# Attention stage: PSUM banks re-divided between score tiles and transposed probabilities, with a new bank-index function for the transposes

A Trainium2 kernel in raw Bass, reviewed for correctness before it was run.

## The reference

~~~python
import numpy as np
import jax
import jax.numpy as jnp
def _softmax(x, axis=-1):
    return jax.nn.softmax(x, axis=axis)
def _gelu(x):
    return jax.nn.gelu(x, approximate=True)
def _silu(x):
    return jax.nn.silu(x)
def _sigmoid(x):
    return jax.nn.sigmoid(x)
def _layernorm(x, axis=-1, eps=1e-05):
    m = jnp.mean(x, axis=axis, keepdims=True)
    v = jnp.var(x, axis=axis, keepdims=True)
    return (x - m) / jnp.sqrt(v + eps)
def _scatter_add(tgt, idx, src, axis=0):
    return tgt.at[idx].add(src)
def _segment_sum(src, seg, n):
    return jax.ops.segment_sum(src, seg, n)
kernel_name = 'mk_cond_seq_d2_seqx_r2_3e1bd3'
def setup_inputs(seed: int=0):
    np.random.seed(seed)
    _w = jnp.asarray
    def _rec_inputs():
        import jax
        import jax.numpy as jnp
        _rk = jax.random.key(seed)
        x = -0.0005207 + 1.001 * jax.random.normal(jax.random.fold_in(_rk, 1), (16, 512, 512), jnp.float32)
        _lenS = 512 - jax.random.randint(jax.random.fold_in(_rk, 7), (16,), 0, max(1, 512 // 4) + 1, jnp.int32)
        _lenS2 = 512 - jax.random.randint(jax.random.fold_in(_rk, 8), (16,), 0, max(1, 512 // 4) + 1, jnp.int32)
        itok_B_34_63 = jax.random.randint(jax.random.fold_in(_rk, 12), (16,), 34, 64, jnp.int32)
        fside_Bx16xSxS_0 = -1.47943e-05 + 1.00017 * jax.random.normal(jax.random.fold_in(_rk, 13), (16, 16, 512, 512), jnp.float32)
        condB_theta = jax.random.uniform(jax.random.fold_in(_rk, 14), (16,), jnp.float32, 0.0, 0.983423)
        condB_phi = jax.random.uniform(jax.random.fold_in(_rk, 15), (16,), jnp.float32, 0.0, 0.961312)
        _validS = jnp.arange(512)[None, :] < _lenS[:, None]
        _validS2 = jnp.arange(512)[None, :] < _lenS2[:, None]
        _causal = jnp.tril(jnp.ones((512, 512), dtype=bool))
        mask_Bx1xSxS_bk0 = jnp.logical_not(jnp.broadcast_to(_validS[:, None, None, :], (16, 1, 512, 512)))
        return (x, itok_B_34_63, fside_Bx16xSxS_0, condB_theta, condB_phi, mask_Bx1xSxS_bk0)
    x, itok_B_34_63, fside_Bx16xSxS_0, condB_theta, condB_phi, mask_Bx1xSxS_bk0 = _rec_inputs()
    def _L0_cond_setup():
        import jax, jax.numpy as jnp
        import numpy as np
        import math
        D_MODEL = 512
        N_HEAD = 16
        HEAD_DIM = D_MODEL // N_HEAD
        D_FF = 2048
        NUM_STEPS = 100.0
        RESCALE = 4000.0
        EPS = 1e-05
        def _sin_emb(t):
            half = D_MODEL // 2
            x = t.astype(jnp.float32) / NUM_STEPS * RESCALE
            freqs = jnp.exp(jnp.arange(half, dtype=jnp.float32) * (-math.log(10000.0) / (half - 1)))
            e = x[:, None] * freqs[None, :]
            return jnp.concatenate([jnp.sin(e), jnp.cos(e)], axis=-1)
        def _ln(x):
            m = jnp.mean(x, axis=-1, keepdims=True)
            v = jnp.var(x, axis=-1, keepdims=True)
            return (x - m) / jnp.sqrt(v + EPS)
        def _gelu2(x):
            return x * jax.nn.sigmoid(1.702 * x)
        key = jax.random.key(seed)
        ks = jax.random.split(key, 24)
        B, S, D, F = (4, 256, D_MODEL, D_FF)
        std = 0.02
        inp = {'src': jax.random.normal(ks[0], (B, S, D), dtype=jnp.float32), 'src_mask': jax.random.randint(ks[1], (B, 1, S, S), 0, 2).astype(bool), 'timestep': jax.random.randint(ks[2], (B,), 0, 100, dtype=jnp.int32), 'attention_bias': jax.random.normal(ks[3], (B, N_HEAD, S, S), dtype=jnp.float32), 'W_ada': jax.random.normal(ks[4], (D, 2 * D), dtype=jnp.float32) * std, 'b_ada': jnp.zeros((2 * D,), dtype=jnp.float32), 'Wq': jax.random.normal(ks[5], (D, D), dtype=jnp.float32) * std, 'bq': jnp.zeros((D,), dtype=jnp.float32), 'Wk': jax.random.normal(ks[6], (D, D), dtype=jnp.float32) * std, 'bk': jnp.zeros((D,), dtype=jnp.float32), 'Wv': jax.random.normal(ks[7], (D, D), dtype=jnp.float32) * std, 'bv': jnp.zeros((D,), dtype=jnp.float32), 'Wo': jax.random.normal(ks[8], (D, D), dtype=jnp.float32) * std, 'bo': jnp.zeros((D,), dtype=jnp.float32), 'W1': jax.random.normal(ks[9], (D, F), dtype=jnp.float32) * std, 'b1': jnp.zeros((F,), dtype=jnp.float32), 'W2': jax.random.normal(ks[10], (F, D), dtype=jnp.float32) * std, 'b2': jnp.zeros((D,), dtype=jnp.float32), 'g2': jnp.ones((D,), dtype=jnp.float32), 'beta2': jnp.zeros((D,), dtype=jnp.float32)}
        return inp
    _L0_cond_all = _L0_cond_setup()
    _L0_cond_in = {k: v for k, v in _L0_cond_all.items() if k in ('W_ada', 'b_ada', 'Wq', 'bq', 'Wk', 'bk', 'Wv', 'bv', 'Wo', 'bo', 'W1', 'b1', 'W2', 'b2', 'g2', 'beta2')}
    del _L0_cond_all
    def _L1_cond_setup():
        import jax, jax.numpy as jnp
        import numpy as np
        key = jax.random.key(seed)
        k1, k2, k3 = jax.random.split(key, 3)
        B, N, D = (16, 2048, 512)
        embeddings = jax.random.normal(k1, (B, N, D), dtype=jnp.float32)
        theta = jax.random.uniform(k2, (B,), dtype=jnp.float32)
        phi = jax.random.uniform(k3, (B,), dtype=jnp.float32)
        return {'embeddings': embeddings, 'theta': theta, 'phi': phi}
    _L1_cond_all = _L1_cond_setup()
    _L1_cond_in = {k: v for k, v in _L1_cond_all.items() if k in ()}
    del _L1_cond_all
    return {'x': x, 'itok_B_34_63': itok_B_34_63, 'fside_Bx16xSxS_0': fside_Bx16xSxS_0, 'condB_theta': condB_theta, 'condB_phi': condB_phi, 'mask_Bx1xSxS_bk0': mask_Bx1xSxS_bk0, 'L0_cond_W_ada': _L0_cond_in['W_ada'], 'L0_cond_b_ada': _L0_cond_in['b_ada'], 'L0_cond_Wq': _L0_cond_in['Wq'], 'L0_cond_bq': _L0_cond_in['bq'], 'L0_cond_Wk': _L0_cond_in['Wk'], 'L0_cond_bk': _L0_cond_in['bk'], 'L0_cond_Wv': _L0_cond_in['Wv'], 'L0_cond_bv': _L0_cond_in['bv'], 'L0_cond_Wo': _L0_cond_in['Wo'], 'L0_cond_bo': _L0_cond_in['bo'], 'L0_cond_W1': _L0_cond_in['W1'], 'L0_cond_b1': _L0_cond_in['b1'], 'L0_cond_W2': _L0_cond_in['W2'], 'L0_cond_b2': _L0_cond_in['b2'], 'L0_cond_g2': _L0_cond_in['g2'], 'L0_cond_beta2': _L0_cond_in['beta2']}
def reference(x, itok_B_34_63, fside_Bx16xSxS_0, condB_theta, condB_phi, mask_Bx1xSxS_bk0, L0_cond_W_ada, L0_cond_b_ada, L0_cond_Wq, L0_cond_bq, L0_cond_Wk, L0_cond_bk, L0_cond_Wv, L0_cond_bv, L0_cond_Wo, L0_cond_bo, L0_cond_W1, L0_cond_b1, L0_cond_W2, L0_cond_b2, L0_cond_g2, L0_cond_beta2):
    import jax
    import jax.numpy as jnp
    def _L0_cond_ref(src, src_mask, timestep, attention_bias, W_ada, b_ada, Wq, bq, Wk, bk, Wv, bv, Wo, bo, W1, b1, W2, b2, g2, beta2):
        import jax, jax.numpy as jnp
        import numpy as np
        import math
        D_MODEL = 512
        N_HEAD = 16
        HEAD_DIM = D_MODEL // N_HEAD
        D_FF = 2048
        NUM_STEPS = 100.0
        RESCALE = 4000.0
        EPS = 1e-05
        def _sin_emb(t):
            half = D_MODEL // 2
            x = t.astype(jnp.float32) / NUM_STEPS * RESCALE
            freqs = jnp.exp(jnp.arange(half, dtype=jnp.float32) * (-math.log(10000.0) / (half - 1)))
            e = x[:, None] * freqs[None, :]
            return jnp.concatenate([jnp.sin(e), jnp.cos(e)], axis=-1)
        def _ln(x):
            m = jnp.mean(x, axis=-1, keepdims=True)
            v = jnp.var(x, axis=-1, keepdims=True)
            return (x - m) / jnp.sqrt(v + EPS)
        def _gelu2(x):
            return x * jax.nn.sigmoid(1.702 * x)
        B, S, D = src.shape
        emb = jax.nn.silu(_sin_emb(timestep)) @ W_ada + b_ada
        scale, shift = jnp.split(emb[:, None, :], 2, axis=-1)
        x = _ln(src) * (1.0 + scale) + shift
        q = (x @ Wq + bq).reshape(B, S, N_HEAD, HEAD_DIM).transpose(0, 2, 1, 3)
        k = (x @ Wk + bk).reshape(B, S, N_HEAD, HEAD_DIM).transpose(0, 2, 1, 3)
        v = (x @ Wv + bv).reshape(B, S, N_HEAD, HEAD_DIM).transpose(0, 2, 1, 3)
        scores = jnp.einsum('bhqd,bhkd->bhqk', q / math.sqrt(HEAD_DIM), k)
        scores = scores + attention_bias
        scores = jnp.where(src_mask, -jnp.inf, scores.astype(jnp.float32))
        probs = jax.nn.softmax(scores, axis=-1).astype(v.dtype)
        ctx = jnp.einsum('bhqk,bhkd->bhqd', probs, v)
        ctx = ctx.transpose(0, 2, 1, 3).reshape(B, S, D)
        x = x + (ctx @ Wo + bo)
        h = _ln(x) * g2 + beta2
        ff = _gelu2(h @ W1 + b1) @ W2 + b2
        return x + ff
    def _L1_cond_ref(embeddings, theta, phi):
        import jax, jax.numpy as jnp
        import numpy as np
        B, N, D = embeddings.shape
        e = embeddings.reshape(B, N, D // 4, 4)
        ct = jnp.cos(theta)[:, None, None]
        st = jnp.sin(theta)[:, None, None]
        cp = jnp.cos(phi)[:, None, None]
        sp = jnp.sin(phi)[:, None, None]
        x0, x1, x2, x3 = (e[..., 0], e[..., 1], e[..., 2], e[..., 3])
        out = jnp.stack([x0 * ct + x1 * st, -x0 * st + x1 * ct, x2 * cp + x3 * sp, -x2 * sp + x3 * cp], axis=-1)
        return out.reshape(B, N, D)
    x = _L0_cond_ref(x, mask_Bx1xSxS_bk0, itok_B_34_63, fside_Bx16xSxS_0, L0_cond_W_ada, L0_cond_b_ada, L0_cond_Wq, L0_cond_bq, L0_cond_Wk, L0_cond_bk, L0_cond_Wv, L0_cond_bv, L0_cond_Wo, L0_cond_bo, L0_cond_W1, L0_cond_b1, L0_cond_W2, L0_cond_b2, L0_cond_g2, L0_cond_beta2)
    x = _L1_cond_ref(x, condB_theta, condB_phi)
    return x
_drawn_inputs = setup_inputs
def setup_inputs(seed=0):
    import zlib
    import numpy as np
    out = dict(_drawn_inputs(seed))
    spreads = {'L0_cond_b_ada': (0.0, 0.1),
     'L0_cond_bq': (0.0, 0.8),
     'L0_cond_bk': (0.0, 0.8),
     'L0_cond_bv': (0.0, 0.1),
     'L0_cond_bo': (0.0, 0.1),
     'L0_cond_b1': (0.0, 0.1),
     'L0_cond_b2': (0.0, 0.1),
     'L0_cond_g2': (1.0, 0.2),
     'L0_cond_beta2': (0.0, 0.36)}
    factors = {'fside_Bx16xSxS_0': 4.512, 'L0_cond_Wq': 8.0, 'L0_cond_Wk': 8.0}
    for name, (base, spread) in spreads.items():
        noise = np.random.default_rng([zlib.crc32(name.encode()), seed]).standard_normal(out[name].shape)
        drawn = base * np.exp(spread * noise) if base else spread * noise
        out[name] = jnp.asarray(drawn.astype(out[name].dtype))
    for name, factor in factors.items():
        out[name] = (out[name] * factor).astype(out[name].dtype)
    return out
~~~

## The kernel before

This version passed the check below.

Parts that the change does not touch are left out, as marked.

~~~python
import math
from contextlib import ExitStack
import numpy as np
import concourse.bass as bass
from concourse import mybir
from concourse.alu_op_type import AluOpType as ALU
F32 = mybir.dt.float32
F32R = mybir.dt.float32r
BF16 = mybir.dt.bfloat16
I32 = mybir.dt.int32
U8 = mybir.dt.uint8
ACT = mybir.ActivationFunctionType
P = 128
EPS = 1e-5
SIGMOID_RATE = 1.702
MASKED = -3.0e38
LOWEST = 3.0e38
ROUND = 12582912.0
TWO_PI_1 = 6.28125
TWO_PI_2 = float(np.float32(round((2 * math.pi - TWO_PI_1) * 2**20) / 2**20))
TWO_PI_3 = 2 * math.pi - TWO_PI_1 - TWO_PI_2
NUM_STEPS, RESCALE = 100.0, 4000.0
# ... lines 23 to 31 left out
def layer_program(nc, x, steps, bias, theta, phi, mask, W_ada, b_ada, Wq, bq, Wk, bk, Wv, bv, Wo, bo,
                  W1, b1, W2, b2, g2, beta2, freqs, out):
    B, S, D = x.shape
    H = bias.shape[1]
    F = W1.shape[1]
    NT, NC = S // P, D // P
    assert (S, D, H, F % P) == (512, 512, 16, 0) and B > 2
    ctx_dram = nc.dram_tensor("context_t", (B, D, S), F32, kind="Internal").ap()
    normal_dram = nc.dram_tensor("normal_rows", (B, S, D), F32, kind="Internal").ap()
    mod_dram = nc.dram_tensor("mod_rows", (B, 2 * D), F32, kind="Internal").ap()
    y_dram = nc.dram_tensor("y_rows_b2", (B, S, D), F32, kind="Internal").ap()
    w1_dram = nc.dram_tensor("w1_parts", (F // P // 2, 7, P, 4 * P), F32, kind="Internal").ap()
    w2_dram = nc.dram_tensor("w2_parts", (F // P, P, 2 * D), F32, kind="Internal").ap()
    with ExitStack() as whole:
        def keep(name, shape, dt=F32):
            return whole.enter_context(nc.sbuf_tensor(name, shape, dt))
        dve_waited, pool_waited = (whole.enter_context(nc.semaphore(n)) for n in ("dve_waited", "pool_waited"))
# ... lines 49 to 59 left out
def setup_block(nc, steps, theta, phi, W_ada, b_ada, W_qkv, b_qkv, freqs, ident, mod, rot, half_pow, WH, WL, bqk,
                load_x, x_in, xn, stats, mean_var, var_eps, rstd, stats_made, stats_done, eps_added, pow_done, normed,
                dve_waited):
    B = steps.shape[0]
    D = W_ada.shape[0]
    NC = D // P
    NE = 2 * NC
    HALF = NC // 2
    QSCALE = 1.0 / math.sqrt(32)
    PI_BELOW = 3.1415925
    with ExitStack() as local:
        def sb(name, shape, dt=F32):
            return local.enter_context(nc.sbuf_tensor(name, shape, dt))
        def sem(name):
            return local.enter_context(nc.semaphore(name))
        wada = sb("wada", [P, NC, 2 * D])
        wst = sb("wst", [P, 3, NC, D])
        NA = HALF + 2
# ... lines 78 to 82 left out
        ti = sb("ti", [P, B], I32)
        tf, tq, tr = (sb(n, [P, B]) for n in ("tf", "tq", "tr"))
        fr = sb("fr", [P, HALF])
        bada = sb("bada", [P, NE])
        bqk_in = sb("bqk_in", [P, 2, NC])
        ps = local.enter_context(nc.psum_tensor("ps_setup", [P, 512], F32))
# ... lines 89 to 91 left out
        with nc.Block() as block:
# ... lines 93 to 123 left out
            def _(dve):
                dve.wait_ge(small_in, 16 * 6)
                dve.tensor_copy(tf[:, :], ti[:, :]).then_inc(made, 1)
                dve.wait_ge(made, 1)
                dve.tensor_scalar(tq[:, :], tf[:, :], 1.0 / NUM_STEPS, None, ALU.mult).then_inc(made, 1)
                dve.wait_ge(made, 2)
                dve.scalar_tensor_tensor(tr[:, :], tq[:, :], -64.0, tf[:, :], ALU.mult, ALU.add).then_inc(made, 1)
                dve.wait_ge(made, 3)
                dve.scalar_tensor_tensor(tr[:, :], tq[:, :], -32.0, tr[:, :], ALU.mult, ALU.add).then_inc(made, 1)
                dve.wait_ge(made, 4)
                dve.scalar_tensor_tensor(tr[:, :], tq[:, :], -4.0, tr[:, :], ALU.mult, ALU.add).then_inc(made, 1)
                dve.wait_ge(made, 5)
                dve.scalar_tensor_tensor(tq[:, :], tr[:, :], 1.0 / NUM_STEPS, tq[:, :], ALU.mult, ALU.add)\
                    .then_inc(made, 1)
                dve.wait_ge(made, 6)
                dve.tensor_scalar(tq[:, :], tq[:, :], RESCALE, None, ALU.mult).then_inc(made, 1)
                dve.wait_ge(made, 7)
                for half in range(2):
                    for c in range(HALF):
                        dve.tensor_scalar(ang[:, half * NA + c, :], tq[:, :], fr[:, c:c + 1], None, ALU.mult)\
                            .then_inc(made, 1)
                dve.wait_ge(made, 11)
# ... lines 146 to 198 left out
            def _(act):
# ... lines 200 to 203 left out
                for n in (1, 0, 2):
# ... lines 205 to 208 left out
                    for c in range(NC):
                        act.activation(WH[n][:, c, :], wst[:, n, c, :], ACT.Copy).then_inc(scaled, 1)
            @block.tensor
            def _(pe):
                pe.wait_ge(wada_in, 16)
                pe.wait_ge(made, 24)
                for o in range(NE):
                    for c in range(NC):
                        e = c if c < HALF else NA + c - HALF
                        mm = pe.matmul(ps[:, o * B:(o + 1) * B], wada[:, c, o * P:(o + 1) * P], silu2[:, e, :],
                                       start=(c == 0), stop=(c == NC - 1))
                mm.then_inc(tab, 1)
def attention_stage(nc, stage, x, steps, bias, theta, phi, mask, W_ada, b_ada, W_qkv, b_qkv, freqs, Wo, bo, bv, ident, mod,
                    rot, half_pow, ctx_dram, normal_dram, mod_dram, dve_waited, pool_waited):
    B, S, D = x.shape
    H = bias.shape[1]
    HD = D // H
    NT = S // P
    NC = D // P
    GH = P // HD
    NG = H // GH
    def sb(name, shape, dt=F32):
        return stage.enter_context(nc.sbuf_tensor(name, shape, dt))
    def sem(name):
        return stage.enter_context(nc.semaphore(name))
    WH = [sb(f"w{n}_hi", [P, NC, D], F32R) for n in "qkv"]
    WL = [sb(f"w{n}_lo", [P, NC, D], F32R) for n in "qkv"]
# ... lines 236 to 255 left out
                load_x, x_in, xn, stats, mean_var, var_eps, rstd, stats_made, stats_done, eps_added, pow_done, normed,
                dve_waited)
    xf = [sb("xf", [P, S]), mask_raw[:, :, :].rearrange("p t k -> p (t k)").bitcast(F32)]
    XH = sb("x_hi", [P, NC, S], F32R)
    XL = sb("x_lo", [P, NC, S], F32R)
    hi = [sb(f"{n}_hi", [P, S], F32R) for n in "qk"]
    lo = [sb(f"{n}_lo", [P, S], F32R) for n in "qk"]
    stacked = [[sb(f"{n}_rows{i}", [3 * HD, GH, S], F32R) for i in range(2)] for n in "qk"]
    VR = 5
    V = sb("v", [P, VR, D])
    prob_first = sb("prob_first", [P, 3, NT // 2, S])
    prob_last = sb("prob_last", [P, 2, NT // 2, S])
    probT = sb("probT", [P, GH, NT, S])
    BR = 5
    biasm = sb("biasm", [P, BR, 2, S])
    maskb = sb("maskb", [P, NT, S], BF16)
    negmax = sb("negmax", [P, 2, NT])
    sums = sb("sums", [P, 2, NT, GH])
    rsum_wide = sb("rsum_wide", [P, NT, GH, HD])
    rsumT = sb("rsumT", [P, S])
    bv_col = sb("bv_col", [P, NC])
    wo, rows, bo_rows = probT[:, 0, :, :], probT[:, 1, 0:2, :], probT[:, 1, 2, :]
    bv_wide = probT[:, 1, 3, 0:NC * B].rearrange("p (c b) -> p c b", b=B)
    def bank(name, n=1):
        t = stage.enter_context(nc.psum_tensor(name, [P, n, 512], F32))
        return t
    NS = 3
    ps_score = bank("ps_score", NS)
    ps_probT = bank("ps_probT", 2)
    ps_ctx = bank("ps_ctx")
    ps_fill = bank("ps_fill", 2)
    rows_in, rows_out = sem("rows_in"), sem("rows_out")
    rows_turned, rows_made, bias_projected = sem("rows_turned"), sem("rows_made"), sem("bias_projected")
    LEAD = 6
    TL = H * NT
    scored = Tally(sem("scored"), TL)
    maxed = Tally(sem("maxed"), TL)
    exped = Tally(sem("exped"), TL)
    turned = Tally(sem("turned"), TL)
    outT_act = Tally(sem("outT_act"), TL // 2)
    outT_dve = Tally(sem("outT_dve"), TL // 2)
    pv_done = Tally(sem("pv_done"), NG * NT)
    masked = Tally(sem("masked"), TL // 2)
    mask_ready = Tally(sem("mask_ready"), 1)
    xt_done = Tally(sem("xt_done"), NC)
    xf_done = Tally(sem("xf_done"), NC)
    xh_done = Tally(sem("xh_done"), NC)
    xl_done = Tally(sem("xl_done"), NC)
    proj_done = Tally(sem("proj_done"), 2 * NG)
    hi_done = Tally(sem("hi_done"), 2 * NG)
    lo_done = Tally(sem("lo_done"), 2 * NG)
    vproj_done = Tally(sem("vproj_done"), NT)
    v_done = Tally(sem("v_done"), NT)
    rsum_done = Tally(sem("rsum_done"), NG)
    wide_done = Tally(sem("wide_done"), NG)
    rt_done = Tally(sem("rt_done"), NG)
    rt_out = Tally(sem("rt_out"), NG)
    ctx_done = Tally(sem("ctx_done"), NG)
    bias_in = [sem(f"bias_in{s}") for s in range(BR)]
# ... lines 315 to 320 left out
    UNITS = 3 * NC
    STACK_K, STACK_Q = (10, 28, 42, 58), (12, 32, 46, 62)
# ... lines 323 to 337 left out
    for first, n, fs in spread:
# ... lines 339 to 342 left out
        for k, unit in enumerate(todo):
            units.setdefault(first + k * n // len(todo), []).append(unit)
    stack_at = {}
    for g in range(2, NG + 2):
        for kind, first in (("k", STACK_K), ("q", STACK_Q)):
            for n in range(3 * GH):
                stack_at.setdefault(first[g - 2] + n // 2, []).append(((kind, g), n // 3, n % 3))
    complete = {f: slot for slot in sorted(units) for f, _ in units[slot]}
    qk_order = [f for f in order if f[0] in "qk"]
    assert len(order) % 2 == 0 and len(qk_order) == 2 * NG
    HI_AT = {("k", 2): 7, ("q", 2): 9, ("k", 3): 25, ("q", 3): 29, ("k", 4): 39, ("q", 4): 43, ("k", 5): 55, ("q", 5): 59}
    OUT_AT = {("x", 0): 31, ("x", 1): 33, ("x", 2): 34, ("x", 3): 36, ("k", 2): 8, ("q", 2): 11, ("v", 2): 13, ("v", 3): 16, ("k", 3): 27, ("q", 3): 30,
              ("k", 4): 41, ("q", 4): 45, ("v", 4): 48, ("k", 5): 57, ("q", 5): 61, ("v", 5): 65}
    NORM_AT, SPLIT_AT = (8, 9, 10, 11), {21: (0,), 22: (1, 2), 23: (3,)}
    STORE_AT, LOAD_AT, MASK_AT = 24, 36, 44
    STATS_AT, AGGR_AT = (43, 47, 50, 59), 62
    ROWS_AT = 50
    START, FIRST, MIDDLE, LAST, END = "start", "first", "middle", "last", "end"
    WHOLE = (FIRST, MIDDLE, LAST)
    AHEAD = (START, FIRST, MIDDLE)
    through = []
    for n in range(TL):
        through.append(("p", n))
        if n % (GH * NT) == NT:
            through.append(("r", n // (GH * NT)))
    place = {what: k for k, what in enumerate(through)}
    assert len(through) % 2 == 0
    def mode_of(b):
        return START if b < 0 else FIRST if b == 0 else MIDDLE if b < B - 1 else LAST
    def runs(mode, f):
        if mode in (FIRST, MIDDLE):
            return True
        ahead = f[0] == "x" or f[1] >= NG
        return ahead if mode == START else (not ahead if mode == LAST else False)
    def slots(mode):
        heads = range(3) if mode == END else range(H)
        return [(j, i) for j in heads for i in range(NT)]
    def completed_at(mode, j, i):
        return [f for f in order if complete[f] == NT * j + i and runs(mode, f)]
    def out_at(mode, b, slot):
        found = [(b - 1, f) for f in order if OUT_AT.get(f) == TL + slot and b >= 0 and runs(mode_of(b - 1), f)]
        return found + [(b, f) for f in order if OUT_AT.get(f) == slot and mode != END and runs(mode, f)]
    def score_tile(mode, b, j, i):
        n = NT * j + i + LEAD
        if n < TL:
            return (b, n // NT, n % NT) if mode in WHOLE else None
        return (b + 1, (n - TL) // NT, n % NT) if mode in AHEAD else None
    def probs(b, j, i):
        return prob_first[:, (H * b + j) % 3, i, :] if i < NT // 2 else prob_last[:, j % 2, i - NT // 2, :]
    def probs_before(b, j, i):
        return divmod(H * b + j - (3 if i < NT // 2 else 2), H)
    def bias_place(b, u):
        k = TL // 2 * b + u
        return k % BR, k // BR + 1
    def copy_out(eng, parity, done, copy, mode, b, j, i):
        if mode in WHOLE and i % 2 == parity:
            turned.wait(eng, b, NT * j + i)
            if j % GH == 0:
                pv_done.wait(eng, b, NT * (j // GH) + i)
            copy(probT[:, j % GH, i, :], ps_probT[:, place["p", NT * j + i] % 2, :]).then_inc(done.sem, 1)
    def group_before(mode, b, g):
        if mode == START or (mode, g) == (FIRST, 0) or (mode == END and g > 0):
            return None
        return (b - 1, NG - 1) if g == 0 else (b, g - 1)
    def group_of(f):
        n = f[1]
        return n // NG, n % NG, n % 2
    def batches(eng, body):
        body(START, -1)
        body(FIRST, 0)
        for b in range(1, B - 1):
            body(MIDDLE, b)
        body(LAST, B - 1)
        body(END, B)
    def rows_event(b, g):
        return (b - 1, 1) if g < 2 else (b, 0)
    def v_event(b, kt):
        return (b - 1, kt + 2) if kt < 2 else (b, kt - 2)
    def wait_rows(eng, mode, b, f):
        kind, n = f
        if mode == START and n == NG:
            return
        prev, pb = (n - 1, b) if n > 2 else (NG + 1, b - 1)
        ahead, g, buf = group_of((kind, prev))
        for rows in (k_rows_in if kind == "k" else q_rows_in)[buf]:
            rows.wait(eng, *rows_event(pb + ahead, g))
    with nc.Block() as block:
        @block.sync
        def _(sp):
            def load_bias(b, u):
# ... lines 433 to 435 left out
                sp.dma_start(biasm[:, s, :, :], src).then_inc(bias_in[s], 16)
            def stack_rows(b, started, f, what, r):
                q = "qk".index(f[0])
                ahead, g, buf = group_of(f)
                if (what, r) == (0, 0):
                    lo_done.wait(sp, b, qk_order.index(f))
                    if not started:
                        old = (b + ahead, g - 2) if g >= 2 else (b + ahead - 1, g + 2)
                        scored.wait(sp, old[0], GH * (old[1] + 1) * NT - 1)
                part = ((hi, hi, lo), (hi, lo, hi))[q][r][q]
                sp.dma_start(stacked[q][buf][HD * r:HD * (r + 1), what, :].bitcast(F32),
                             part[HD * what:HD * (what + 1), :].bitcast(F32))\
                    .then_inc((q_rows_in, k_rows_in)[q][buf][what].sem, 16)
            def body(mode, b):
                if mode == START:
# ... lines 451 to 460 left out
                for j, i in slots(mode):
# ... lines 462 to 489 left out
                    if (j % GH, i) == (2, 0) and before is not None:
                        ctx_done.wait(sp, b, g)
                        cb, cg = before
                        sp.dma_start(ctx_dram[bass.ds(cb, 1), cg * P:(cg + 1) * P, :].rearrange("o p s -> p (o s)"),
                                     rsumT[:, :]).then_inc(ctx_out.sem, 16)
                if mode == START:
                    sp.wait_ge(rows_made, 4)
# ... lines 497 to 522 left out
                    for c in range(NC):
                        split_x(-1, c)
                if mode in WHOLE:
                    mask_in.wait(pool, b - 1, 0)
                    masked.wait(pool, b - 1, TL // 2 - 1)
                    pool.sem_inc(pool_waited, 1)
                    pool.tensor_scalar(maskb[:, :, :], mask_raw[:, :, :].bitcast(U8), MASKED, 1.0, ALU.mult, ALU.mult)\
                        .then_inc(mask_ready.sem, 1)
                    mask_ready.wait(pool, b, 0)
                    for u in range(TL // 2):
                        if u == NORM_AT[0] - 1 and mode != LAST:
                            spread_of(b)
                        if u in NORM_AT and mode != LAST:
                            norm(b, NORM_AT.index(u))
                        for c in SPLIT_AT.get(u, ()):
                            if mode != LAST:
                                split_x(b, c)
                        j, half = u // 2, u % 2
                        s, loads = bias_place(b, u)
                        pool.wait_ge(bias_in[s], 16 * loads)
                        tile = biasm[:, s, :, :]
                        pool.tensor_tensor(tile, tile, maskb[:, 2 * half:2 * half + 2, :], ALU.add).then_inc(masked.sem, 1)
            batches(pool, body)
        @block.tensor
        def _(pe):
            def wait_turn_bank(mode, b, k):
                k -= 2
                while True:
                    if k < 0:
                        mode, b, k = mode_of(b - 1), b - 1, k + len(through)
                    kind, n = through[k]
                    if mode == START or kind == "p" and mode in WHOLE or kind == "r" and group_before(mode, b, n) is not None:
                        break
                    k -= 2
                if kind == "p":
                    (outT_act if n % 2 == 0 else outT_dve).wait(pe, b, n // 2)
                else:
                    rt_out.wait(pe, b, n)
            def wait_bank(mode, b, f):
                k = order.index(f) - 2
                if k < 0 and mode == START or k >= 0 and not runs(mode, order[k]):
                    return
                kind, n = order[k]
                ub = b if k >= 0 else b - 1
                if kind == "x":
                    xf_done.wait(pe, ub, n)
                elif kind == "v":
                    v_done.wait(pe, ub, n - 2)
                else:
                    lo_done.wait(pe, ub, qk_order.index((kind, n)))
            def fill(mode, b, f, unit):
                kind, n = f
                ps = ps_fill[:, order.index(f) % 2, :]
                if unit == 0:
                    wait_bank(mode, b, f)
                if kind == "x":
                    if n == 0:
                        normed.wait(pe, b, NT - 1)
                    for t in range(NT):
                        mm = pe.transpose(ps[:, t * P:(t + 1) * P], xn[:, t, n * P:(n + 1) * P], ident[:, :])
                    mm.then_inc(xt_done.sem, 1)
                    return
                c, part = unit // 3, unit % 3
# ... lines 586 to 588 left out
                else:
# ... lines 590 to 594 left out
                    left, right = (WH, WL, WH)[part][q][:, c, cols], (XH, XH, XL)[part][:, c, :]
                mm = pe.matmul(ps, left, right, start=(unit == 0), stop=(unit == UNITS - 1))
                if unit == UNITS - 1:
                    mm.then_inc(vproj_done.sem if kind == "v" else proj_done.sem, 1)
            def body(mode, b):
                if mode == START:
# ... lines 601 to 606 left out
                    for a in range(2):
                        for c in range(NC):
                            mm = pe.transpose(ps_probT[0:B, a, c * P:(c + 1) * P], mod[:, a, c, :], ident[:, :])
                    mm.then_inc(rows_turned, 1)
                for j, i in slots(mode):
                    g, h = j // GH, j % GH
                    before = group_before(mode, b, g)
                    for kt in ((i - 1, i) if before is not None and h == 0 and i % 2 == 1 else ()):
# ... lines 615 to 621 left out
                        for hh in range(GH):
                            head = GH * pg + hh
                            mm = pe.matmul(ps_ctx[HD * hh:HD * (hh + 1), 0, :], V[:, (NT * pb + kt) % VR, HD * head:HD * (head + 1)],
                                           probT[:, hh, kt, :], start=(kt == 0), stop=(kt == NT - 1),
                                           skip_group_check=True)
                        mm.then_inc(pv_done.sem, 1)
                    t = score_tile(mode, b, j, i)
                    if t is not None:
# ... lines 630 to 632 left out
                        if n >= NS:
                            maxed.wait(pe, sb_, n - NS)
                        else:
                            maxed.wait(pe, sb_ - 1, TL - NS + n)
                        if si == 0:
                            q_rows_in[sg % 2][sj % GH].wait(pe, *rows_event(sb_, sg))
                            k_rows_in[sg % 2][sj % GH].wait(pe, *rows_event(sb_, sg))
                        pe.matmul(ps_score[:, (TL * sb_ + n) % NS, :], stacked[0][sg % 2][:, sj % GH, si * P:(si + 1) * P],
                                  stacked[1][sg % 2][:, sj % GH, :], start=True, stop=True).then_inc(scored.sem, 1)
                    for f, unit in units.get(NT * j + i, []):
                        if mode != END and runs(mode, f):
                            fill(mode, b, f, unit)
                    if mode in WHOLE:
                        if i == 0:
                            exped.wait(pe, b, NT * j + NT - 1)
                        k = place["p", NT * j + i]
                        wait_turn_bank(mode, b, k)
                        for tq in range(NT):
                            mm = pe.transpose(ps_probT[:, k % 2, tq * P:(tq + 1) * P],
                                              probs(b, j, tq)[:, i * P:(i + 1) * P], ident[:, :])
                        mm.then_inc(turned.sem, 1)
                    if h == 1 and i == 0 and before is not None:
                        wide_done.wait(pe, b, g)
                        k = place["r", g]
                        wait_turn_bank(mode, b, k)
                        for tq in range(NT):
                            mm = pe.transpose(ps_probT[:, k % 2, tq * P:(tq + 1) * P],
                                              rsum_wide[:, tq, :, :].rearrange("p h d -> p (h d)"), ident[:, :])
                        mm.then_inc(rt_done.sem, 1)
                if mode == START:
                    pe.wait_ge(rows_in, 16 * 3)
                    pe.wait_ge(rows_made, 3)
                    for c in range(NC):
                        mm = pe.matmul(ps_ctx[0:B, 0, :], bv_wide[:, c, :], wo[:, c, :], start=(c == 0), stop=(c == NC - 1))
                    mm.then_inc(bias_projected, 1)
                    pe.wait_ge(rows_made, 2)
            batches(pe, body)
        @block.scalar
        def _(act):
            def body(mode, b):
                if mode == START:
                    exped.credit(act, TL)
                    outT_act.credit(act, TL // 2)
                    hi_done.credit(act, NG)
                    rt_out.credit(act, NG + 1)
                    wide_done.credit(act, NG + 1)
                for j, i in slots(mode):
                    g, h = j // GH, j % GH
                    slot = NT * j + i
                    if mode == FIRST and slot == NT:
                        act.wait_ge(rows_out, 16)
                    copy_out(act, 0, outT_act, lambda o, ps: act.activation(o, ps, ACT.Copy), mode, b, j, i)
                    if h == 1 and i == 1 and group_before(mode, b, g) is not None:
                        rt_done.wait(act, b, g)
                        ctx_out.wait(act, b if g else b - 1, g - 1 if g else NG - 1)
                        act.activation(rsumT[:, :], ps_probT[:, place["r", g] % 2, :], ACT.Copy).then_inc(rt_out.sem, 1)
                    before = group_before(mode, b, g)
                    if (h, i) == (0, 2) and before is not None:
                        rsum_done.wait(act, b, g)
                        rt_done.wait(act, b - 1 if g == 0 else b, NG - 1 if g == 0 else g - 1)
                        act.activation(rsum_wide[:, :, :, :],
                                       sums[:, before[1] % 2, :, :].unsqueeze(3).broadcast_to([P, NT, GH, HD]), ACT.Copy)\
                            .then_inc(wide_done.sem, 1)
                    if mode != END:
                        for kind, n in [f for f in completed_at(mode, j, i) if f[0] == "x"]:
                            xt_done.wait(act, b, n)
                            if n == 0 and mode != START:
                                proj_done.wait(act, b, NG - 1)
                                vproj_done.wait(act, b, 1)
                            act.activation(XH[:, n, :], ps_fill[:, order.index((kind, n)) % 2, :], ACT.Identity,
                                           bias=mod[:, 1, n, b + 1:b + 2], scale=mod[:, 0, n, b + 1:b + 2])\
                                .then_inc(xh_done.sem, 1)
                    t = score_tile(mode, b, j, i)
                    if t is not None:
                        tb, tj, ti = t
                        maxed.wait(act, tb, NT * tj + ti)
                        e = act.activation(probs(tb, tj, ti), probs(tb, tj, ti), ACT.Exp,
                                           bias=negmax[:, tj % 2, ti:ti + 1], scale=-1.0,
                                           accum_out=sums[:, (tj // GH) % 2, ti, tj % GH:tj % GH + 1])
                        e.then_inc(exped.sem, 1)
                    if mode != END:
                        for f in [f for f in order if HI_AT.get(f) == slot and runs(mode, f)]:
# ... lines 715 to 723 left out
        def _(dve):
# ... lines 725 to 735 left out
            def body(mode, b):
# ... lines 737 to 743 left out
                for j, i in slots(mode):
# ... lines 745 to 794 left out
                    if mode == START and slot == ROWS_AT:
                        dve.wait_ge(rows_turned, 1)
                        dve.tensor_copy(rows[0:B, 0, :], ps_probT[0:B, 0, :]).then_inc(rows_made, 1)
                        dve.wait_ge(rows_in, 16 * 3)
                        dve.tensor_tensor(bo_rows[0:B, :], ps_probT[0:B, 1, :], bo_rows[0:B, :], ALU.add).then_inc(rows_made, 1)
                        dve.wait_ge(rows_in, 16 * 3)
                        dve.tensor_copy(bv_wide, bv_col[:, :].unsqueeze(2).broadcast_to([P, NC, B])).then_inc(rows_made, 1)
# ... lines 802 to 808 left out
                    if before is not None:
# ... lines 810 to 813 left out
                        if h == 1 and i == 3:
                            pv_done.wait(dve, b, NT * g + NT - 1)
                            rt_out.wait(dve, b, g)
                            dve.tensor_tensor(rsumT[:, :], ps_ctx[:, 0, :], rsumT[:, :], ALU.mult)\
                                .then_inc(ctx_done.sem, 1)
            batches(dve, body)
# ... lines 820 to 825 left out
def ffn_stage(nc, stage, W1, b1, W2, b2, g2, beta2, Wo, ident, rot, half_pow, ctx_dram, normal_dram, mod_dram,
              y_dram, w1_dram, w2_dram, out, dve_waited, pool_waited):
    B, S, D = out.shape
    F = W1.shape[1]
    NT, NC, NF = S // P, D // P, F // P
    NP = B // 2
    NS = NF // 2
    assert (B % 2, NT, NC, NF) == (0, 4, 4, 16)
    def sb(name, shape, dt=F32):
        return stage.enter_context(nc.sbuf_tensor(name, shape, dt))
    def sem(name):
        return stage.enter_context(nc.semaphore(name))
    N_A11, N_S2, N_A12, N_S3, N_S1, N_A22, N_S4 = range(7)
    NW = 7
    WR, VR = 10, 4
    w1r = sb("w1_ring", [P, WR, 2, 2 * P], F32R)
    w2r = sb("w2_ring", [P, VR, 2, D], F32R)
    HH, HL = (sb(f"h_{n}", [P, NW, 2, S], F32R) for n in ("hi", "lo"))
# ... lines 844 to 846 left out
    GHI, GLO = (sb(f"g_{n}", [P, 2, S], F32R) for n in ("hi", "lo"))
# ... lines 848 to 861 left out
    ps = stage.enter_context(nc.psum_tensor("ps_first", [P, 4, 512], F32))
    ps_out = stage.enter_context(nc.psum_tensor("ps_out", [P, NT, 512], F32))
    X, Y, Z, W = range(4)
    BANK = (X, Y, X, Z, W, Z, W)
    PREP_BANK = (Y, X, Z, W)
    COLS = (0, 2, 1, 3)
# ... lines 868 to 895 left out
    def w1_place(p, s, n):
        r = (NS * p + s) * NW + n
        return r % WR, len([k for k in range(NS * NW, r + 1) if k % WR == r % WR])
    def w1_left(eng, r):
        if r >= 0:
# ... lines 901 to 928 left out
    SPLITS = [(N_A11, 0, 0, 0), (N_A12, 0, 0, 2), (N_A11, 1, 0, 1), (N_A12, 1, 0, 3), (N_S4, 0, 1, 2), (N_S4, 1, 1, 3)]
    SPLITS += [(N_S2, 0, 0, 0), (N_S2, 1, 0, 1), (N_S3, 0, 1, 2), (N_S3, 1, 1, 3), (N_S1, 0, 1, 0), (N_S1, 1, 1, 1),
               (N_A22, 0, 0, 2), (N_A22, 1, 0, 3)]
    T_OF = (2, 5, 0, 3, 1, 4, 6, 7)
    last_split = {n: max(k for k, split in enumerate(SPLITS) if split[0] == n) for n in range(NW)}
    with nc.Block() as block:
        @block.sync
        def _(sp):
# ... lines 937 to 1094 left out
            for s in range(WR):
                sp.wait_ge(w1_out[s], 16 * len(range(s, NS * NW, WR)))
            for s in range(VR):
                sp.wait_ge(w2_out[s], 16 * len(range(s, NF, VR)))
        @block.tensor
        def _(pe):
            def product(p, s, n):
                place, loads = w1_place(p, s, n)
                if p == 0:
                    w1_lo.wait(pe, s, n)
                else:
                    pe.wait_ge(w1_in[place], 16 * loads)
                if s == 0:
                    hl_done.wait(pe, p, last_split[n])
# ... lines 1109 to 1126 left out
                for c in range(2):
                    cols = slice(c * P, (c + 1) * P)
                    for k, (w, h) in enumerate(((0, HH), (1, HH), (0, HL))):
                        mm = pe.matmul(ps[:, BANK[n], :], w1r[:, place, w, cols], h[:, n, c, :],
                                       start=(c == 0 and k == 0 and not onto), stop=(c == 1 and k == 2), skip_group_check=True)
                mm.then_inc(prod.sem, 1)
            def onto_out(p, e, m):
                k = 2 * NF * p + NF * e + m
# ... lines 1135 to 1140 left out
                for t in range(NT):
# ... lines 1142 to 1146 left out
                    for n, (a, w) in enumerate(((GHI, 0), (GLO, 0), (GHI, 1))):
                        mm = pe.matmul(ps_out[:, t, :], a[:, k % 2, cols], w2r[:, k % VR, w, :],
                                       start=(m == 0 and n == 0), stop=(m == NF - 1 and n == 2))
                    mm.then_inc(ffn2.sem, 1)
            def project(q, j):
                e, t = divmod(j, NT)
                bank = PREP_BANK[t]
                if e:
                    if q > 0:
                        y_done.wait(pe, q, t)
                elif bank == X:
                    c11_out.wait(pe, q - 1, NS - 1)
                else:
                    (u2_done, c21_done, c12_done)[(Y, Z, W).index(bank)].wait(pe, q - 1, NS - 1)
                if (q, e) == (0, 1):
                    pe.wait_ge(ctx_second, 16 * NT)
# ... lines 1163 to 1166 left out
                for c in range(NC):
                    mm = pe.matmul(bank_of(q, j), ctx_of(q, e)[:, c, t * P:(t + 1) * P], wo[:, c, :], start=(c == 0),
                                   stop=(c == NC - 1), skip_group_check=True)
                mm.then_inc(projected.sem, 1)
            def turn(q, e, i):
                bank = PREP_BANK[i]
                z_done.wait(pe, q, NT * e + NT - 1)
                if e:
# ... lines 1175 to 1177 left out
                for t in range(NT):
                    mm = pe.transpose(ps[:, bank, t * P:(t + 1) * P], yr[:, e, t, COLS[i] * P:(COLS[i] + 1) * P], ident[:, :])
                mm.then_inc(zT_done.sem, 1)
            for j in range(2 * NT):
                project(0, j)
# ... lines 1183 to 1219 left out
        def _(act):
            def tanh(p, s, i, at):
                done = (c11_out, c22_done, c21_done, c12_done)[i]
                done.wait(act, p, s)
                k = 4 * s + i
                g_done.wait(act, p if k >= 2 else p - 1, k - 2 if k >= 2 else 4 * NS - 2 + k)
                act.activation(tmp[:, I_TH[i % 2], :], tmp[:, at, :], ACT.Tanh, scale=SIGMOID_RATE / 2).then_inc(th_done.sem, 1)
            def split_g(p, e, m):
# ... lines 1228 to 1234 left out
                if k >= 2:
                    act.wait_ge(ffn2.sem, NT * (k - 1))
                    act.wait_ge(glo_done.sem, k - 1)
                act.activation(GHI[:, k % 2, :], src, ACT.Copy).then_inc(ghi_done.sem, 1)
            def make_w1(s, which):
                w1_raw[s // 2].wait(act, 0)
                for n in which:
                    r = NW * s + n
                    w1_left(act, r - WR)
                    if n in (N_S1, N_S2, N_S3, N_S4):
                        s_done.wait(act, s, (N_S1, N_S2, N_S3, N_S4).index(n))
                    act.activation(w1r[:, r % WR, 0, :], raw(s, n), ACT.Copy).then_inc(w1_hi.sem, 1)
            def make_w2(k):
                act.wait_ge(w2_raw[k % 2], 16 * (k // 2 + 1))
                w2_left(act, k - VR)
                act.activation(w2r[:, k % VR, 0, :], raw_w2(k), ACT.Copy).then_inc(w2_hi.sem, 1)
            def take_columns(q, e, i):
                c = COLS[i]
# ... lines 1253 to 1259 left out
            def split_columns(q, k):
# ... lines 1261 to 1265 left out
                else:
                    t_done.wait(act, q, T_OF[k - 6])
                act.activation(HH[:, n, c, :], hf_of(e, cc), ACT.Copy).then_inc(hh_done.sem, 1)
            def cross(p, e, t):
                b = 2 * p + e
# ... lines 1271 to 1276 left out
                for n in range(2):
                    act.activation(o[:, :, 2 * n], y[:, :, 2 * n + 1], ACT.Copy, scale=rot[:, n, b:b + 1])
                    mm = act.activation(o[:, :, 2 * n + 1], y[:, :, 2 * n], ACT.Copy, scale=rot[:, 4 + n, b:b + 1])
                mm.then_inc(crossed.sem, 1)
            for e in range(2):
                for i in range(NC):
# ... lines 1283 to 1289 left out
            for p in range(NP):
                ahead = p + 1 < NP
                for s in range(NS):
# ... lines 1293 to 1296 left out
                    else:
                        u2_done.wait(act, p, s - 1)
                    act.activation(tmp[:, I_P1, :], ps[:, X, :], ACT.Copy).then_inc(p1_out.sem, 1)
                    if p == 0 and s + 1 < NS:
                        make_w1(s + 1, range(3))
# ... lines 1302 to 1436 left out
        def _(dve):
# ... lines 1438 to 1486 left out
            def rotate(p, e, t):
# ... lines 1488 to 1491 left out
                for n in range(2):
                    mm = dve.scalar_tensor_tensor(o[:, :, 2 * n:2 * n + 2], y[:, :, 2 * n:2 * n + 2], rot[:, 2 + n, b:b + 1],
                                                  o[:, :, 2 * n:2 * n + 2], ALU.mult, ALU.add)
                mm.then_inc(rotated.sem, 1)
            def combine(q):
                for c in range(2):
# ... lines 1498 to 1610 left out
_INS = ['x', 'itok_B_34_63', 'fside_Bx16xSxS_0', 'condB_theta', 'condB_phi', 'mask_Bx1xSxS_bk0', 'L0_cond_W_ada',
# ... lines 1612 to 1623 left out
def kernel(**inputs):
# ... lines 1625 to 1628 left out
    for name, a in arrays_of(inputs).items():
        arrays[f"in_{name}_dram"] = a
        args.append(nc.dram_tensor(f"in_{name}_dram", a.shape, mybir.dt.from_np(a.dtype), kind="ExternalInput").ap())
    out = nc.dram_tensor("out_0_dram", inputs['x'].shape, F32, kind="ExternalOutput").ap()
# ... lines 1633 to 1635 left out
~~~

## The change

The attention stage gives one PSUM bank from the score ring to the ring that holds transposed probabilities, so scores use two banks and transposes three. With three transpose banks, TensorE can run further ahead of the ScalarE and VectorE copies that empty them. A batch has 68 transposes, which is not a multiple of three, so the bank comes from a running count over batches in `turn_bank`, and the reuse wait steps back by `NTB`.

~~~diff
--- before.py
+++ after.py
@@ -278,11 +278,11 @@
     bv_wide = probT[:, 1, 3, 0:NC * B].rearrange("p (c b) -> p c b", b=B)
     def bank(name, n=1):
         t = stage.enter_context(nc.psum_tensor(name, [P, n, 512], F32))
         return t
-    NS = 3
+    NS, NTB = 2, 3
     ps_score = bank("ps_score", NS)
-    ps_probT = bank("ps_probT", 2)
+    ps_probT = bank("ps_probT", NTB)
     ps_ctx = bank("ps_ctx")
     ps_fill = bank("ps_fill", 2)
     rows_in, rows_out = sem("rows_in"), sem("rows_out")
     rows_turned, rows_made, bias_projected = sem("rows_turned"), sem("rows_made"), sem("bias_projected")
@@ -365,9 +365,10 @@
         through.append(("p", n))
         if n % (GH * NT) == NT:
             through.append(("r", n // (GH * NT)))
     place = {what: k for k, what in enumerate(through)}
-    assert len(through) % 2 == 0
+    def turn_bank(b, what):
+        return (len(through) * (b + 1) + place[what]) % NTB
     def mode_of(b):
         return START if b < 0 else FIRST if b == 0 else MIDDLE if b < B - 1 else LAST
     def runs(mode, f):
         if mode in (FIRST, MIDDLE):
@@ -398,9 +399,9 @@
         if mode in WHOLE and i % 2 == parity:
             turned.wait(eng, b, NT * j + i)
             if j % GH == 0:
                 pv_done.wait(eng, b, NT * (j // GH) + i)
-            copy(probT[:, j % GH, i, :], ps_probT[:, place["p", NT * j + i] % 2, :]).then_inc(done.sem, 1)
+            copy(probT[:, j % GH, i, :], ps_probT[:, turn_bank(b, ("p", NT * j + i)), :]).then_inc(done.sem, 1)
     def group_before(mode, b, g):
         if mode == START or (mode, g) == (FIRST, 0) or (mode == END and g > 0):
             return None
         return (b - 1, NG - 1) if g == 0 else (b, g - 1)
@@ -545,16 +546,16 @@
             batches(pool, body)
         @block.tensor
         def _(pe):
             def wait_turn_bank(mode, b, k):
-                k -= 2
+                k -= NTB
                 while True:
                     if k < 0:
                         mode, b, k = mode_of(b - 1), b - 1, k + len(through)
                     kind, n = through[k]
                     if mode == START or kind == "p" and mode in WHOLE or kind == "r" and group_before(mode, b, n) is not None:
                         break
-                    k -= 2
+                    k -= NTB
                 if kind == "p":
                     (outT_act if n % 2 == 0 else outT_dve).wait(pe, b, n // 2)
                 else:
                     rt_out.wait(pe, b, n)
@@ -655,9 +656,9 @@
                         wide_done.wait(pe, b, g)
                         k = place["r", g]
                         wait_turn_bank(mode, b, k)
                         for tq in range(NT):
-                            mm = pe.transpose(ps_probT[:, k % 2, tq * P:(tq + 1) * P],
+                            mm = pe.transpose(ps_probT[:, turn_bank(b, through[k]), tq * P:(tq + 1) * P],
                                               rsum_wide[:, tq, :, :].rearrange("p h d -> p (h d)"), ident[:, :])
                         mm.then_inc(rt_done.sem, 1)
                 if mode == START:
                     pe.wait_ge(rows_in, 16 * 3)
@@ -684,9 +685,9 @@
                     copy_out(act, 0, outT_act, lambda o, ps: act.activation(o, ps, ACT.Copy), mode, b, j, i)
                     if h == 1 and i == 1 and group_before(mode, b, g) is not None:
                         rt_done.wait(act, b, g)
                         ctx_out.wait(act, b if g else b - 1, g - 1 if g else NG - 1)
-                        act.activation(rsumT[:, :], ps_probT[:, place["r", g] % 2, :], ACT.Copy).then_inc(rt_out.sem, 1)
+                        act.activation(rsumT[:, :], ps_probT[:, turn_bank(b, ("r", g)), :], ACT.Copy).then_inc(rt_out.sem, 1)
                     before = group_before(mode, b, g)
                     if (h, i) == (0, 2) and before is not None:
                         rsum_done.wait(act, b, g)
                         rt_done.wait(act, b - 1 if g == 0 else b, NG - 1 if g == 0 else g - 1)
~~~

## The check

The check is the build for the chip, then a run in the instruction-level simulator with its race detector on. The run must end, and the outputs must be finite and agree with the reference within bounds. The ways it can end:

A. it passes
B. a data race: two accesses to the same memory (SBUF, PSUM or DRAM) that nothing orders, a PSUM bank conflict among them
C. a semaphore race: a wait that different increments can meet, or an increment or clear that is not ordered with a wait and can change what the wait sees
D. deadlock or hang: instructions wait on each other for ever, whether the build finds the cycle, the simulator stops, or the run times out
E. NaN or inf turns up in an output or on the way
F. wrong values: finite, but they differ from the reference by more than the check allows
G. a read of memory that was never written or still holds another tile's data, or an access out of bounds
H. the build refuses the kernel: no space, an operand or instruction that the hardware rules do not allow, or a check of the builder such as low-precision accumulation
I. the chip stops the program with an error

## The review, before the run

**Space.** `ps_score` 2 + `ps_probT` 3 + `ps_ctx` 1 + `ps_fill` 2 = 8 banks, which is all of PSUM. `ps_setup` lives in the setup block's local stack. It fits.

**Score ring, NS = 2.** PE writes bank `(TL * sb_ + n) % NS` after `maxed.wait(pe, sb_, n - NS)`, or `TL - NS + n` in the batch before. 64 is even, so the ring continues across batches. PE slot s needs max s+4, which DVE makes in slot s-2, so no wait cycle appears. The DVE read is not shown and is taken to index with `NS`.

**Reuse wait.** `through` has 64 "p" and 4 "r" entries, 68 in all. `k -= NTB` with `k + len(through)` moves the running index by multiples of 3, which matches `turn_bank`. For batch 0, places 0 to 2 step back to START places 65 to 67, all "p" and met by credits. In END, "r" 0 steps from place 5 to 2 to -1, then to LAST's p63. These counts are sound if the writer also uses `turn_bank`.

**Row set-up in START.** The `mod` transposes use banks 0 and 1. PE waits for `rows_made` before batch 0, so that reuse is ordered.

**"r" transposes.** Writer and reader both use `turn_bank(b, ("r", g))`. They agree.

**"p" transposes: the least trusted place.** The reader in `copy_out` now takes `ps_probT[:, turn_bank(b, ("p", NT * j + i)), :]`. The writer is outside every hunk and still reads `pe.transpose(ps_probT[:, k % 2, tq * P:(tq + 1) * P], probs(b, j, tq)...)`. So PE cycles two banks, the copies cycle three, and the wait assumes three.

Batch 0, where `turn_bank` = (68 + place) % 3 = (2 + place) % 3:

| transpose | PE writes | copy reads | PE waits for |
|---|---|---|---|
| p0 | bank 0 | bank 2 (ACT) | START credit |
| p1 | bank 1 | bank 0 (DVE) | START credit |
| p2 | bank 0 | bank 1 (ACT) | START credit |
| p3 | bank 1 | bank 2 (DVE) | p0's copy |

- DVE's copy of p1 reads bank 0 after `turned` reaches p1. PE writes p2 into bank 0 having waited only for START's credit. In slot 2 PE also waits for max 6, which DVE makes in slot 0, before the slot-1 copy. Nothing visible orders p2's write with that read.
- The next pair is the same. ACT's copy of p2 reads bank 1, while p3 writes bank 1 after waiting only for p0's copy.
- These are unordered accesses by two engines to one bank and the same partitions. The Trainium skill's PSUM page (PSUM — Partial Sum Buffer) says the hardware does not arbitrate such a pair.
- ACT's copy of p0 reads bank 2. START fills only banks 0 and 1, and the first "r" transpose to reach bank 2 in batch 0 is g = 2, (68 + 39) % 3 = 2. So bank 2 is unwritten at that point and the simulator returns NaN, which goes into `probT` and the context matmul.

Even without races the values would be wrong, because p1's copy takes p0's block or a mixture with p2. F can only come after the race detector and the NaN.

**Which report comes first.** The p0 copy of unwritten PSUM and the p1/p2 conflict lie within a few instructions of each other. A stop at the unwritten read would be G. If it is caught as a NaN in an instruction it is E. If NaN is only judged later, the race detector stops the run on bank 0. Conflicting pairs recur all through the ring, so the race is the broader failure.

**Other items.** Shapes, dtypes and slices are unchanged and legal. Each `then_inc` still pairs with the same wait. No engine waits for a count that no longer arrives.

Chances: A 1%, B 54%, C 1%, D 1%, E 19%, F 4%, G 18%, H 1%, I 1%.

Forecast: B.

## The result

The version read memory that it had not written, or went out of bounds.

~~~text
RuntimeError: Attempt to read data for psum tensor ps_probT (id: 3) accessed memory that's uninitialized
~~~

## Why

**The fault.** The change makes `ps_probT` three banks deep and adds a bank function:

`return (len(through) * (b + 1) + place[what]) % NTB`

Both sides of the "r" transposes use it, and so does the reader of the "p" transposes, `copy_out`. The writer of the "p" transposes lies in no hunk and keeps the old index:

`mm = pe.transpose(ps_probT[:, k % 2, tq * P:(tq + 1) * P],`
`probs(b, j, tq)[:, i * P:(i + 1) * P], ident[:, :])`

There `k = place["p", NT * j + i]`. With the "p" transposes TensorE therefore fills banks 0 and 1 only, while ScalarE and VectorE empty three.

**How the message arises.** `through` holds 64 "p" and 4 "r" entries, 68 in all. In batch 0 the first transpose, p0, has place 0.

1. PE writes p0 to bank `0 % 2` = 0 and increments `turned`.
2. ScalarE has parity 0, so it copies p0 from bank (68 × 1 + 0) % 3 = 2.
3. Nothing has written bank 2. The START row transposes use `ps_probT[0:B, a, ...]` with `a` in 0 and 1.
4. The "r" transposes do use `turn_bank`. In batch 0, r0 is skipped because `group_before` gives None. r1 has place 22 and bank 90 % 3 = 0. r2 has place 39 and bank 107 % 3 = 2, far later.
5. Lines left out are common to both versions. In the passing version the tensor had two banks, so they cannot hold a literal write to bank 2.

The simulator refuses the read with the printed message about `ps_probT`. The message names no bank and no instruction, but the waits fix the place. The next copy that reads bank 2 is p3's, (68 + 3) % 3 = 2. PE may write p3 only after `wait_turn_bank` has gone back from place 3 to place 0 and waited for p0's copy, so p0's copy must come first. p1's copy reads bank 0 and p2's reads bank 1, and PE has by then written both.

**Repair.** None is shown. The smallest is to index the "p" write as the "r" write already is (not run):

`mm = pe.transpose(ps_probT[:, turn_bank(b, through[k]), tq * P:(tq + 1) * P],`

This is a cure: writer and reader then compute the same bank from the same event. It also makes the reuse wait true. `wait_turn_bank` steps back by `NTB`, and adding `len(through)` on crossing into the previous batch keeps the running count in step with `turn_bank`. Clearing bank 2 beforehand would only remove this message, because p0's copy would still fetch something other than p0.

**Not involved.** The bank budget still adds up to eight (2 + 3 + 1 + 2). The `turn_bank` arithmetic, the `wait_turn_bank` edits and both "r" edits agree with each other. The change of `NS` from 3 to 2 concerns `ps_score`, which the message does not name.

**Not settled.** By the code, PE writes p2 into bank 0 after `wait_turn_bank` has waited only for a START credit, and p1's copy reads that bank. The run stopped before reporting any race, so whether the detector would have flagged this pair is unknown. VectorE's reads of `ps_score` are left out, and no run of a repaired version shows that the two-bank score ring passes.

## On a chip

Yes, it would do harm. The Trainium skill's PSUM page says PSUM data is not reset within a process, so p0's copy would take from bank 2 whatever was last left there (zeros if nothing has written it in a fresh process), and by the code about two in three of the "p" copies read a bank other than the one PE wrote for them. The same page says accesses by two engines to one bank and quadrant at the same time raise a collision error, which the p1 copy against the p2 write could bring about.

## The review in hindsight

The review named the cause: the "p" transposes still write `k % 2` while `copy_out` reads through `turn_bank`. It even worked out the read that stopped the run: "ACT's copy of p0 reads bank 2", a bank that is "unwritten at that point". It still forecast B, with G at 18%.

The step that went wrong is the ranking. It said that the simulator "returns NaN", which treats the read as something that flows on, and it chose B because "the race is the broader failure". How often a fault recurs does not decide which report comes first.

The waits in its own table pointed to G. p0's copy needs `turned` to reach only p0, whereas the conflict on bank 0 needs p1 turned and p1's copy begun against p2's write. These events lie on different engines and no semaphore in the printed lines puts one before the other, so the order was likely rather than certain. The read of bank 2, however, was wrong under any timing, while a collision on bank 0 depended on an overlap; whether the detector needs one is not shown.

## What to carry to other kernels

When a ring of buffers changes depth or indexing, list every access to that tensor, writers and readers, and check that each uses the new index; a writer that no hunk touches can be the one left behind. Then tabulate the first few trips: bank written, bank read, bank waited for. A bank that only the reader reaches is an uninitialised read on its first use, and the simulator may stop there before it reports any race from the same mismatch.
